# A change to a kernel

A Trainium2 kernel in raw Bass for eight cores. Each change is traced through the code before it is run; then its result is given, and at the end why.

## The inputs

From the reference program:

~~~python
kernel_name = 'mk_prb_d1_jaxref_1024_94cc3e'
def setup_inputs(seed: int = 0):
    np.random.seed(seed)
    _w = jnp.asarray
    def _L0_attn_setup():
        import jax, jax.numpy as jnp
        import numpy as np
        D_MODEL = 1024
        OMEGA_DIM = 64
        VQ_CODES = 256
        VQ_DIM = 64
        N_PARAMS = OMEGA_DIM * (OMEGA_DIM - 1) // 2
        TRIU_R, TRIU_C = np.triu_indices(OMEGA_DIM, k=1)
        RMS_EPS = 1e-06
        NORM_EPS = 1e-12
        def _normalize(v):
            n = jnp.linalg.norm(v, axis=-1, keepdims=True)
            return v / jnp.maximum(n, NORM_EPS)
        def _rmsnorm(x, w):
            ms = jnp.mean(x * x, axis=-1, keepdims=True)
            return x * jax.lax.rsqrt(ms + RMS_EPS) * w
        key = jax.random.key(seed)
        ks = jax.random.split(key, 12)
        B, L = (16, 4096)
        s = 0.02
        return {'x': jax.random.normal(ks[0], (B, L, D_MODEL), jnp.float32), 'omega_proj_w': jax.random.normal(ks[1], (N_PARAMS, D_MODEL), jnp.float32) * s, 'omega_proj_b': jnp.zeros((N_PARAMS,), jnp.float32), 'omega_out_w': jax.random.normal(ks[2], (D_MODEL, OMEGA_DIM), jnp.float32) * s, 'omega_out_b': jnp.zeros((D_MODEL,), jnp.float32), 'vq_proj_in_w': jax.random.normal(ks[3], (VQ_DIM, D_MODEL), jnp.float32) * s, 'vq_proj_in_b': jnp.zeros((VQ_DIM,), jnp.float32), 'vq_proj_out_w': jax.random.normal(ks[4], (D_MODEL, VQ_DIM), jnp.float32) * s, 'vq_proj_out_b': jnp.zeros((D_MODEL,), jnp.float32), 'codebook': jax.random.normal(ks[5], (VQ_CODES, VQ_DIM), jnp.float32), 'omega_mix': jnp.float32(0.1), 'vq_mix': jnp.float32(0.05), 'norm_w': jnp.ones((D_MODEL,), jnp.float32)}
    _L0_attn_in = _L0_attn_setup()
    def _L0_ffn_setup():
        import jax, jax.numpy as jnp
        import numpy as np
        def _binarize(w):
            alpha = jax.lax.stop_gradient(jnp.mean(jnp.abs(w), axis=1, keepdims=True))
            bw = alpha * jnp.sign(w)
            return w + jax.lax.stop_gradient(bw - w)
        key = jax.random.key(seed)
        k1, k2, k3, k4, k5 = jax.random.split(key, 5)
        D, H = (1024, 4096)
        x = jax.random.normal(k1, (64, 196, D), dtype=jnp.float32)
        w1 = jax.random.normal(k2, (H, D), dtype=jnp.float32) * 0.02
        b1 = jax.random.normal(k3, (H,), dtype=jnp.float32) * 0.02
        w2 = jax.random.normal(k4, (D, H), dtype=jnp.float32) * 0.02
        b2 = jax.random.normal(k5, (D,), dtype=jnp.float32) * 0.02
        return {'x': x, 'w1': w1, 'b1': b1, 'w2': w2, 'b2': b2}
    _L0_ffn_in = _L0_ffn_setup()
    _d = {
        "L0_attn_x": _L0_attn_in["x"],
        "L0_attn_omega_proj_w": _L0_attn_in["omega_proj_w"],
        "L0_attn_omega_proj_b": _L0_attn_in["omega_proj_b"],
        "L0_attn_omega_out_w": _L0_attn_in["omega_out_w"],
        "L0_attn_omega_out_b": _L0_attn_in["omega_out_b"],
        "L0_attn_vq_proj_in_w": _L0_attn_in["vq_proj_in_w"],
        "L0_attn_vq_proj_in_b": _L0_attn_in["vq_proj_in_b"],
        "L0_attn_vq_proj_out_w": _L0_attn_in["vq_proj_out_w"],
        "L0_attn_vq_proj_out_b": _L0_attn_in["vq_proj_out_b"],
        "L0_attn_codebook": _L0_attn_in["codebook"],
        "L0_attn_omega_mix": _L0_attn_in["omega_mix"],
        "L0_attn_vq_mix": _L0_attn_in["vq_mix"],
        "L0_attn_norm_w": _L0_attn_in["norm_w"],
        "L0_ffn_w1": _L0_ffn_in["w1"],
        "L0_ffn_b1": _L0_ffn_in["b1"],
        "L0_ffn_w2": _L0_ffn_in["w2"],
        "L0_ffn_b2": _L0_ffn_in["b2"],
    }
    _x0 = _d["L0_attn_x"]
    _d["L0_attn_x"] = jax.random.normal(jax.random.fold_in(jax.random.key(seed), 1), (16, 4096, 1024), dtype=_x0.dtype)
    del _x0
    return _d
~~~

## The kernel

This version passes the check below. Parts that the changes do not touch are left out, as marked.

~~~python
import dataclasses
import numpy as np
import concourse.bass as bass
import concourse.mybir as mybir
from concourse.bass_utils import run_bass_kernel_spmd
from contextlib import ExitStack
F32 = mybir.dt.float32
BF16 = mybir.dt.bfloat16
FP8 = mybir.dt.float8e4
ALU = mybir.AluOpType
AF = mybir.ActivationFunctionType
AX = mybir.AxisListType
B, L, D, H = 16, 4096, 1024, 4096
NCORE = 8
NB = B // NCORE
TCORE = NB * L
NGRP = TCORE // 128
NTILE = TCORE // 512
OD, VQN, VQD = 64, 256, 64
LN_EPS = 1e-5
RMS_EPS = 1e-6
NDEF = 4
LAG = 6
NOP = 35
PREP_O = {1: (8, 16), 2: (28, 32), 3: (32, 40), 4: (43, 51), 5: (54, 62)}
PREP_H = {2: (16, 28), 4: (40, 43), 5: (51, 54), 6: (62, 64)}
MEAN_AT = {2: 5, 6: 1}
TTR_O = {(2, 6): (0, 3), (2, 7): (3, 6), (3, 0): (30, 33),
         (6, 2): (0, 3), (6, 3): (3, 6), (6, 4): (6, 9), (6, 5): (9, 12), (6, 6): (12, 15), (6, 7): (15, 18)}
TTR_H = {3: (6, 30), 7: (18, 33)}
CHAIN_AT = {3: 1, 7: 0}
TR_AT = {3: (0,), 4: (1,), 5: (2,), 6: (3,)}
ALPHA_G = ((0, 2), (2, 4), (4, 6), (6, 8), (8, 10), (10, 12), (12, 16), (16, 20), (20, 24), (24, 28), (28, 32))
ALPHA_AT = {1: 0, 2: 1, 5: 2, 7: 3, 8: 4, 9: 5, 11: 6, 14: 7, 17: 8, 19: 9, 22: 10}
XN_AT = {0: 0, 5: 1, 14: 2, 21: 3}
SQ_AT = {8: 0, 15: 1, 22: 2, 29: 3}
LIE_AT = {3: 0, 10: 1, 17: 2, 24: 3}
def bc(ap, parts, free):
    return dataclasses.replace(ap, ap=[[0, parts]] + list(free))
def ramp_h1():
    order = []
    for i in range(32 + LAG):
        if i < 32:
            order.append((0, i))
        if i >= LAG:
            order.append((1, i - LAG))
    return order
RAMP = ramp_h1()
def z_order():
    order = []
    for t in range(NDEF, NTILE):
        order += [(t, j) for j in range(4)]
        if 9 <= t < 9 + NDEF:
            order += [(t - 9, j) for j in range(4)]
    return order
ZN = {tj: n for n, tj in enumerate(z_order())}
def rc(g):
    return 8 * (g // 4) + g % 4
def nmc(g):
    return rc(g) + 4
def h1_seq(t, m):
    if t < 2:
        return RAMP.index((t, m))
    return 32 * t + m
def signs_by(i):
    if i < LAG:
        return i + 4
    if i < 32:
        return LAG + 4 + (8 * (i - LAG)) // 5
    return signs_by(31) + (3 * (i - 31)) // 5
def group_of(i):
    return [a <= i < b for a, b in ALPHA_G].index(True)
def o2_bank(o):
    if o < 6:
        return (3, 4, 5, 6, 7, 2)[o]
    return 3 + o % 2
def build_program():
    nc = bass.Bass("TRN2", target_bir_lowering=False)
    def din(name, shape):
        return nc.dram_tensor(name, shape, F32, kind="ExternalInput").ap()
    x_h = din("x", [TCORE, D])
    out_h = nc.dram_tensor("out", [TCORE, D], F32, kind="ExternalOutput").ap()
    w1_h = din("w1t", [32, 128, D])
    w2_h = din("w2t", [32, 128, D])
    b1_h = din("b1c", [128, 32])
    b2_h = din("b2", [1, D])
    gam_h = din("gam", [1, D])
    opw_h = din("opwz", [32, 96, D])
    opb_h = din("opbz", [96, 32])
    vqw_h = din("vqw", [VQD, D])
    vqb_h = din("vqb", [VQD, 1])
    stack_h = din("owstack", [128, D])
    rows_h = din("obrows", [2, D])
    cbT_h = din("cbT", [VQD, VQN])
    cbz_h = din("cbz", [128, 2 * 128])
    mix_h = din("mix", [1, 2])
    eye_h = din("eyef", [128, 128])
    rev_h = din("rev", [1, VQN])
    ctx = ExitStack()
    def sb(name, shape, dtp):
        return ctx.enter_context(nc.sbuf_tensor(name, shape, dtp))
# ... lines 102 to 114 left out
    eyef = sb("eyef_s", [128, 128], F32)
    ones128 = sb("ones128", [128, 128], F32)
    eyeb = sb("eyeb", [128, 128], BF16)
    alpha1 = sb("alpha1", [128, 32], F32)
    b1c = sb("b1c_s", [128, 32], F32)
    konst = sb("konst", [128, 5], F32)
# ... lines 121 to 132 left out
    P = sb("P", [96, 32], F32)
# ... lines 134 to 142 left out
    U = sb("U", [64, 64], F32)
# ... lines 144 to 146 left out
    def over(base, name, shape, dtp, off):
        return nc.alloc_sbuf_tensor_at(name, shape, dtp, offset=nc.lookup_mloc(base).addr + off)
# ... lines 149 to 162 left out
    b2_rep = over(wreg, "b2_rep", [128, D], F32, 12288)
    wab = over(wreg, "wab", [128, 8 * 128], F32, 12288)
    KB = [ctx.enter_context(nc.psum_tensor(f"K{i}", [128, 512], F32)) for i in range(8)]
    def sem(name):
        return ctx.enter_context(nc.semaphore(name))
# ... lines 168 to 179 left out
    st_d = [sem(f"st_d{i}") for i in range(3)]
    pe_tr = sem("pe_tr"); dve_tr = sem("dve_tr"); act_tr = sem("act_tr"); act_eye = sem("act_eye")
    pe_h1 = sem("pe_h1"); pe_o2 = sem("pe_o2"); pe_al = sem("pe_al"); pe_a2 = sem("pe_a2")
    pe_lie = sem("pe_lie"); pe_g1 = sem("pe_g1"); pe_ch = sem("pe_ch"); pe_fin = sem("pe_fin")
    act_sgn = sem("act_sgn"); act_gelu = sem("act_gelu"); act_xh = sem("act_xh")
    act_xn = sem("act_xn"); act_sq = sem("act_sq"); act_xnb = sem("act_xnb")
    dve_init = sem("dve_init"); dve_red = sem("dve_red"); dve_al = sem("dve_al"); dve_mv = sem("dve_mv")
    dve_acc = sem("dve_acc"); dve_ev = sem("dve_ev")
    dve_y = sem("dve_y"); dve_pre = sem("dve_pre"); dve_z = sem("dve_z"); dve_hs = sem("dve_hs")
# ... lines 189 to 191 left out
    def xn_of(t):
        return xn_b if t == 1 else xn_a
    def g_of(t):
        return g1 if t == 1 else g0
    def xh_of(t):
        s = t if t < NDEF else NDEF
        return xh[:, 512 * s: 512 * (s + 1)]
    def ystage(t, j):
        if t < 2:
            return wslot(j)
        return zbuf[:, D * j: D * (j + 1)]
    def xslot(t, j):
        if t < NDEF:
            e = (4 * t + j) % 3
            return pring[:, D * e: D * (e + 1)]
        return zbuf[:, D * j: D * (j + 1)]
    def wslot(i):
        r = (0, 1, 4, 5)[i % 4]
        return wreg[:, D * r: D * (r + 1)]
    def w1slot(i):
        e = i % 8
        if e < 4:
            return wslot(e)
        if e < 6:
            return w1x[:, D * (e - 4): D * (e - 3)]
        return xbr[:, D * (e - 6): D * (e - 5)]
    def op_ring(e):
        return wslot(e)
    def pslot(g):
        if g == 3:
            return x0last[:, :]
        if 4 <= g < 8:
            return x1buf[:, D * (g - 4): D * (g - 3)]
        return pring[:, D * (g % 3): D * (g % 3 + 1)]
    def trbank(t, j, hf):
        n = 2 * j + hf
        return KB[(3, 4, 5, 0, 1, 2, 6, 7)[n]] if t == 0 else KB[3 + n % 3]
    def tr_by_act(t, j):
        return j == 2 if t == 0 else j % 2 == 1
    def tr_count(t, j, act):
        return sum(2 for tt in range(2) for jj in range(4) if (tt, jj) <= (t, j) and tr_by_act(tt, jj) == act)
    def rowbuf(t, j):
        if t < 2 and j >= 2:
            return xnb_x[:, D * (j - 2): D * (j - 1)]
        return xnb[:, D * (j % 2): D * (j % 2 + 1)]
    def p_landed(g):
        if 3 <= g < 8:
            return ld_q[g - 3], 16
        return ld_p[g % 3], 16 if g < 3 else 16 * ((g - 8) // 3 + 2)
    def sync_prog(sy):
        def prep_load(g):
            if 8 <= g < 11:
                sy.wait_ge(dve_acc, 8)
            elif g >= 11:
                sy.wait_ge(dve_acc, g - 2)
            sy.dma_start(out=pslot(g), in_=x_h[128 * g: 128 * (g + 1), :]).then_inc(p_landed(g)[0], 16)
        issued = {"x": 8}
        def prep_upto(last):
            for g in range(issued["x"], min(last + 1, NGRP)):
                prep_load(g)
            issued["x"] = max(issued["x"], last + 1)
        def xb_load(t, j):
            if 4 * t + j >= 10:
                sy.wait_ge(act_xnb, 4 * t + j - 1)
            else:
                sy.wait_ge(act_sgn, 32)
                sy.wait_ge(dve_red, 32)
            sy.dma_start(out=xbr[:, D * (j % 2): D * (j % 2 + 1)],
                         in_=x_h[512 * t + 128 * j: 512 * t + 128 * (j + 1), :]).then_inc(ld_xb[j % 2], 16)
        def w_load(i):
            if i < 32:
                if i >= 8:
                    sy.wait_ge(act_sgn, i - 7)
                    sy.wait_ge(dve_red, i - 7)
                sy.dma_start(out=w1slot(i), in_=w1_h[i, :, :]).then_inc(ld_w1[i % 8], 16)
            else:
                n = i - 7 if i < 36 else i - 3
                sy.wait_ge(act_sgn, n)
                sy.wait_ge(dve_red, n)
                sy.dma_start(out=wslot(i), in_=w2_h[i - 32, :, :]).then_inc(ld_w[i % 4], 16)
        def z_load(t, j):
            sy.wait_ge(st[j], 16 * t)
            sy.dma_start(out=zbuf[:, D * j: D * (j + 1)],
                         in_=x_h[512 * t + 128 * j: 512 * t + 128 * (j + 1), :]).then_inc(ld_z[j], 16)
        def turn(t, j):
            sy.wait_ge(act_xnb, 4 * t + j + 1)
            sy.wait_ge(pe_h1, 32 * t)
            sy.dma_start_transpose(out=xn_of(t)[:].rearrange("p (c q) -> p c q", c=8)[:, :, 128 * j: 128 * (j + 1)],
                                   in_=rowbuf(t, j)).then_inc(ld_tr[j], 16)
        def def_load(d, j):
            e = 4 * d + j
            if e >= 3:
                sy.wait_ge(st_d[e % 3], 16 * (e // 3))
            else:
                sy.wait_ge(dve_acc, NGRP)
            sy.dma_start(out=xslot(d, j),
                         in_=x_h[512 * d + 128 * j: 512 * d + 128 * (j + 1), :]).then_inc(ld_d[e % 3], 16)
        def op_load(b, i):
# ... lines 290 to 292 left out
            elif (e - 4) % NOP < 33:
                sy.wait_ge(dve_ttr, 33 * ((e - 4) // NOP) + (e - 4) % NOP + 1)
            else:
                sy.wait_ge(pe_fin, (e - 4) // NOP + 1)
            slot = op_ring(e)
# ... lines 298 to 301 left out
            elif i == 33:
                sy.dma_start(out=slot, in_=stack_h[:, :]).then_inc(ld_op[e % 4], 16)
            else:
                sy.dma_start(out=slot[0:2, :], in_=rows_h[:, :]).then_inc(ld_op[e % 4], 16)
        for g in range(4):
# ... lines 307 to 317 left out
        for t in range(1, NTILE):
# ... lines 319 to 323 left out
            if t in PREP_H:
                for g in range(*PREP_H[t]):
                    prep_upto(g + 3 if t == 2 else g + 2)
            if t >= NDEF:
                z_load(t, 3)
# ... lines 329 to 346 left out
            for u in range(8):
                if t in PREP_O and u < PREP_O[t][1] - PREP_O[t][0]:
                    prep_upto(PREP_O[t][0] + u + (3 if t == 1 else 2))
                if t >= 2 and t < NTILE - 1 and u == 0:
                    turn(t + 1, 2)
# ... lines 352 to 364 left out
    def gpsimd_prog(g):
        def rs(gg):
            c = gg % 4
            g.wait_ge(dve_mv, gg + 1)
            g.tensor_tensor(ve[:, c: c + 1], mv[:, 2 * c + 1: 2 * c + 2], konst[:, 0:1], ALU.add)
            g.tensor_tensor(ve[:, 4 + c: 5 + c], mv[:, 2 * c: 2 * c + 1], konst[:, 4:5], ALU.mult)
            g.drain()
            g.tensor_tensor(stt[:, rc(gg): rc(gg) + 1], ve[:, c: c + 1], konst[:, 1:2], ALU.pow)
            g.drain()
            g.tensor_tensor(stt[:, nmc(gg): nmc(gg) + 1], ve[:, 4 + c: 5 + c], stt[:, rc(gg): rc(gg) + 1],
                            ALU.mult).then_inc(pool_rs, 1)
        def r2(n):
            c = n % 4
            g.wait_ge(act_sq, n + 1)
            g.tensor_tensor(ve2[:, c: c + 1], ms[:, c: c + 1], konst[:, 2:3], ALU.add)
            g.drain()
            g.tensor_tensor(rstd2[:, c: c + 1], ve2[:, c: c + 1], konst[:, 1:2], ALU.pow).then_inc(pool_r2, 1)
        def store(t, j):
            if t < NDEF:
                g.wait_ge(dve_ev, 8 * t + 2 * j + 2)
            else:
                g.wait_ge(dve_y, 8 * (t - NDEF) + 2 * j + 2)
            g.dma_start(out=out_h[512 * t + 128 * j: 512 * t + 128 * (j + 1), :],
                        in_=ystage(t, j)).then_inc(st[j], 16)
        def store_def(d, j):
            e = 4 * d + j
            g.wait_ge(dve_z, ZN[(d, j)] + 1)
            g.wait_ge(st[j], 16 * (d + 1))
            g.dma_start(out=out_h[512 * d + 128 * j: 512 * d + 128 * (j + 1), :],
                        in_=xslot(d, j), accum_op=ALU.add).then_inc(st_d[e % 3], 16)
# ... lines 395 to 412 left out
        for t in range(1, NTILE):
# ... lines 414 to 431 left out
            for u in range(8):
                if t == 1 and u == 0:
                    store(0, 3)
                if u in (2, 4, 6):
                    store(t, u // 2 - 1)
                if t in CHAIN_AT and u == CHAIN_AT[t]:
                    g.wait_ge(dve_ch, 5 * (t // 4) + 1)
                    g.tensor_tensor(vqs[:, :], vqs[:, :], konst[0:1, 3:4], ALU.pow).then_inc(pool_vq, 1)
                if t in PREP_O and u < PREP_O[t][1] - PREP_O[t][0]:
                    rs(PREP_O[t][0] + u)
                if 9 <= t < 9 + NDEF and u in (2, 4, 6):
                    r2(ZN[(t - 9, u // 2 - 1)])
                    store_def(t - 9, u // 2 - 1)
        t = NTILE - 1
        for hf in range(2):
            g.wait_ge(dve_y, 8 * (t - NDEF) + 7 + hf)
            g.dma_start(out=out_h[512 * t + 384: 512 * t + 512, 512 * hf: 512 * hf + 512],
                        in_=ystage(t, 3)[:, 512 * hf: 512 * hf + 512]).then_inc(st[3], 16)
        for j in range(3):
            g.wait_ge(st[j], 16 * NTILE)
        g.wait_ge(st[3], 16 * NTILE + 16)
        for e in range(3):
            g.wait_ge(st_d[e], 16 * len(range(e, 4 * NDEF, 3)))
    def bc_cols(tl, col, n):
        a = tl[:, col: col + 1]
        return dataclasses.replace(a, ap=[list(a.ap[0]), [0, n]])
    def tensor_prog(t_):
        s1v = s1T[:].rearrange("p (m h c) -> p m h c", h=128, c=8)
        def tr(t, j):
            t_.wait_ge(act_xnb, 4 * t + j + 1)
            b = rowbuf(t, j)
            for hf in range(2):
                n = 2 * j + hf
                if t == 1 and n >= 3:
                    jj = (n - 3) // 2
                    if tr_by_act(1, jj):
                        t_.wait_ge(act_tr, tr_count(1, jj, True) - 1 + (n - 3) % 2)
                    else:
                        t_.wait_ge(dve_tr, tr_count(1, jj, False) - 1 + (n - 3) % 2)
                bank = trbank(t, j, hf)
                for c in range(4):
                    mm = t_.matmul(bank[:, 128 * c: 128 * (c + 1)], b[:, 512 * hf + 128 * c: 512 * hf + 128 * (c + 1)],
                                   eyeb[:, :], start=True, stop=True)
                mm.then_inc(pe_tr, 1)
        def h1(t, m):
            q = h1_seq(t, m)
            if q >= 3:
                t_.wait_ge(act_gelu, q - 2)
            if t == 0:
                t_.wait_ge(act_sgn, m + 1)
            bank = KB[q % 3]
            src = xn_of(t)
            if m == 0 and t < 2:
                t_.wait_ge(dve_tr, tr_count(t, 3, False))
                t_.wait_ge(act_tr, tr_count(t, 3, True))
            if m == 0 and t >= 2:
                for j in range(4):
                    t_.wait_ge(ld_tr[j], 16 * (t - 1))
            for c in range(8):
                mm = t_.matmul(bank[:, :], s1v[:, m, :, c],
                               src[:, 512 * c: 512 * (c + 1)], start=(c == 0), stop=(c == 7))
            mm.then_inc(pe_h1, 1)
        def o2_unit(t, u):
            o = 8 * t + u
            j, hf = u // 2, u % 2
            gsrc = g_of(t)
            if o < 8:
                t_.wait_ge(dve_ev, o - 5)
            else:
                t_.wait_ge(dve_ev, o - 1)
            bank = KB[o2_bank(o)]
            for k in range(32):
                if u == 0:
                    t_.wait_ge(act_gelu, h1_seq(t, k) + 1)
                mm = t_.matmul(bank[:, :], gsrc[:, 512 * k + 128 * j: 512 * k + 128 * (j + 1)],
                               s2T[:, D * k + 512 * hf: D * k + 512 * (hf + 1)],
                               start=(k == 0), stop=(k == 31))
            mm.then_inc(pe_o2, 1)
        def lie(t, j):
            n = ZN[(t, j)]
            if n >= 1:
                t_.wait_ge(dve_pre, n)
            if t == 7 and j == 0:
                t_.wait_ge(dve_hm, 2)
            t_.wait_ge(act_xh, t + 1)
            t_.wait_ge(dve_mb, t // 8 + 1)
            w = xh_of(t)[0:65, 128 * j: 128 * (j + 1)]
            M = Mb[t // 8]
            t_.matmul(KB[5][:, :], w, M[0:65, 0:512], start=True, stop=True)
            t_.matmul(KB[6][:, :], w, M[0:65, 512:1024], start=True, stop=True).then_inc(pe_lie, 1)
        def mean_rows(b):
            t_.wait_ge(dve_hs, b + 1)
            if b == 1:
                t_.wait_ge(dve_pre, ZN[(6, 3)] + 1)
            t_.matmul(KB[5][:, :], ones128[:, :], acc[:, 0:512], start=True, stop=True)
            t_.matmul(KB[6][:, :], ones128[:, :], acc[:, 512:1024], start=True, stop=True).then_inc(pe_g1, 1)
        def chain(b, step):
            mb = KB[7]
            if step == 0:
                t_.wait_ge(dve_par, b + 1)
                if b == 0:
                    t_.wait_ge(ld_late, 32)
                t_.matmul(mb[0:64, 0:32], eyef[0:96, 64:128], P[0:96, :], start=True, stop=True)
                for v in range(2):
                    t_.matmul(mb[0:128, 64 + v: 65 + v], cbT[0:64, 128 * v: 128 * (v + 1)], vqc[0:64, 0:1],
                              start=True, stop=True)
                t_.matmul(mb[0:1, 66:67], vqc[0:64, 0:1], vqc[0:64, 0:1],
                          start=True, stop=True).then_inc(pe_ch, 1)
            if step == 1:
                t_.wait_ge(dve_ch, 5 * b + 2)
                t_.matmul(mb[0:64, 128:192], U[0:64, 0:64], eyef[0:64, 0:64], start=True, stop=True)
                t_.matmul(mb[0:1, 256:384], sc_c[:, 0:1], eyef[:, :], start=True, stop=True)
                t_.matmul(mb[0:1, 384:512], sc_c[:, 1:2], eyef[:, :],
                          start=True, stop=True).then_inc(pe_ch, 1)
            if step == 2:
                t_.wait_ge(dve_ch, 5 * b + 3)
                t_.matmul(mb[0:64, 192:256], omg[0:64, 0:64], omg[0:64, 0:64], start=True, stop=True)
                t_.matmul(mb[0:128, 68:69], rowS[0:1, 0:128], ones128[0:1, 0:1], start=True, stop=True)
                t_.matmul(mb[0:128, 69:70], rowS[0:1, 128:256], ones128[0:1, 0:1],
                          start=True, stop=True).then_inc(pe_ch, 1)
            if step == 3:
                t_.wait_ge(dve_ch, 5 * b + 4)
                t_.matmul(mb[0:64, 0:64], om2[0:64, 0:64], omg[0:64, 0:64], start=True, stop=True)
                t_.matmul(mb[0:128, 72:73], cbz[:, 0:128], ohc[:, 0:1], start=True, stop=False)
                t_.matmul(mb[0:128, 72:73], cbz[:, 128:256], ohc[:, 1:2],
                          start=False, stop=True).then_inc(pe_ch, 1)
            if step == 4:
                t_.wait_ge(dve_ch, 5 * b + 5)
                for i in (33, 34):
                    e = NOP * b + i
                    t_.wait_ge(ld_op[e % 4], 16 * (e // 4 + 1))
                if b == 1:
                    t_.wait_ge(dve_pre, ZN[(7, 3)] + 1)
                sk = op_ring(NOP * b + 33)
                rw = op_ring(NOP * b + 34)
                for hf in range(2):
                    s = slice(512 * hf, 512 * hf + 512)
                    t_.matmul(KB[5 + hf][0:65, :], km1[:, 0:65], sk[:, s], start=True, stop=False)
                    mm = t_.matmul(KB[5 + hf][0:65, :], km2[0:2, 0:65], rw[0:2, s], start=False, stop=True)
                mm.then_inc(pe_fin, 1)
        t_.wait_ge(dve_init, 2)
        t_.wait_ge(act_eye, 1)
        for j in range(4):
            tr(0, j)
        for i in range(32 + LAG):
            for j in TR_AT.get(i, ()):
                tr(1, j)
            if i < 32:
                h1(0, i)
            if i in ALPHA_AT:
                q = ALPHA_AT[i]
                a, b = ALPHA_G[q]
                t_.wait_ge(dve_red, b)
                if q >= 2:
                    t_.wait_ge(dve_al, q - 1)
                for w in range(a, b):
                    e = w % 8
                    mm = t_.matmul(KB[6 + q % 2][:, w - a: w - a + 1], wab[:, 128 * e: 128 * (e + 1)], ones128[:, 0:1],
                                   start=True, stop=True)
                mm.then_inc(pe_al, 1)
            if i >= LAG:
                h1(1, i - LAG)
        t_.wait_ge(dve_al, len(ALPHA_G))
        for k in range(32):
            t_.wait_ge(act_sgn, 33 + k)
            for o in range(5):
                j, hf = o // 2, o % 2
                mm = t_.matmul(KB[o2_bank(o)][:, :], g0[:, 512 * k + 128 * j: 512 * k + 128 * (j + 1)],
                               s2T[:, D * k + 512 * hf: D * k + 512 * (hf + 1)],
                               start=(k == 0), stop=(k == 31))
                if k == 31:
                    mm.then_inc(pe_o2, 1)
        t_.wait_ge(act_gelu, 64)
        for k in range(32):
            if k == 16:
                t_.wait_ge(dve_red, 64)
                t_.matmul(KB[0][:, :], ones128[:, :], wreg[:, 2048:2560], start=True, stop=True)
                t_.matmul(KB[1][:, :], ones128[:, :], wreg[:, 2560:3072], start=True, stop=True).then_inc(pe_a2, 1)
            mm = t_.matmul(KB[2][:, :], g0[:, 512 * k + 256: 512 * k + 384],
                           s2T[:, D * k + 512: D * k + 1024], start=(k == 0), stop=(k == 31))
        mm.then_inc(pe_o2, 1)
        o2_unit(0, 6)
        o2_unit(0, 7)
        for u in range(8):
            o2_unit(1, u)
        for t in range(2, NTILE):
            for m in range(32):
                if t == 2 and m < 3:
                    t_.wait_ge(dve_ev, 6)
                h1(t, m)
                if t >= NDEF and m in LIE_AT:
                    lie(t, LIE_AT[m])
            for u in range(8):
                if t in MEAN_AT and u == MEAN_AT[t]:
                    mean_rows(t // 4)
                if t in CHAIN_AT and 0 <= u - CHAIN_AT[t] < 5:
                    chain(t // 4, u - CHAIN_AT[t])
                if 9 <= t < 9 + NDEF and u % 2 == 1:
                    lie(t - 9, u // 2)
                o2_unit(t, u)
    def vector_prog(v):
        done = {"acc": 0}
        def stats(g):
            x = pslot(g)
            s = st6[:, 12 * (g % 2): 12 * (g % 2 + 1)]
            c = g % 4
            v.wait_ge(*p_landed(g))
            v.bn_stats(s[:, 0:6], x[:, 0:512])
            v.bn_stats(s[:, 6:12], x[:, 512:1024])
            v.drain()
            if g >= 4:
                v.wait_ge(pool_rs, g - 3)
            v.bn_aggr(mv[:, 2 * c: 2 * c + 2], s).then_inc(dve_mv, 1)
        def accum(g):
            v.wait_ge(pool_rs, g + 1)
            if g % 32 == 0:
                v.tensor_scalar(acc[:], pslot(g), stt[:, rc(g): rc(g) + 1], None, ALU.mult).then_inc(dve_acc, 1)
            else:
                v.scalar_tensor_tensor(acc[:], pslot(g), stt[:, rc(g): rc(g) + 1], acc[:],
                                       ALU.mult, ALU.add).then_inc(dve_acc, 1)
            v.drain()
        def accum_to(last):
            for g in range(done["acc"], last + 1):
                accum(g)
            done["acc"] = last + 1
        def prep(g):
            stats(g)
            accum_to(g - 1)
        def red(i):
            v.wait_ge(ld_w1[i % 8], 16 * (i // 8 + 1))
            if i >= 8:
                v.wait_ge(pe_al, group_of(i - 8) + 1)
            v.tensor_reduce(wab[:, 128 * (i % 8): 128 * (i % 8 + 1)],
                            w1slot(i).rearrange("p (h c) -> p h c", c=8),
                            axis=AX.X, op=ALU.add, apply_absolute_value=True).then_inc(dve_red, 1)
        def alpha(q):
            a, b = ALPHA_G[q]
            v.wait_ge(pe_al, q + 1)
            v.tensor_scalar(alpha1[:, a: b], KB[6 + q % 2][:, 0: b - a], 1.0 / D, None,
                            ALU.mult).then_inc(dve_al, 1)
        def copy_tr(t, j):
            for hf in range(2):
                v.wait_ge(pe_tr, 8 * t + 2 * j + hf + 1)
                v.tensor_copy(xn_of(t)[:].rearrange("p (c q) -> p c q", c=8)[:, 4 * hf: 4 * hf + 4, 128 * j: 128 * (j + 1)],
                              trbank(t, j, hf)[:, :].rearrange("p (c q) -> p c q", c=4)).then_inc(dve_tr, 1)
        def w2abs(kp):
            i = 32 + 2 * kp
            v.wait_ge(ld_w[i % 4], 16 * ((i - 32) // 4 + 1))
            v.wait_ge(ld_w[i % 4 + 1], 16 * ((i - 32) // 4 + 1))
            if kp == 0:
                lo, n, dst = 0, 2, 3
            elif kp % 2 == 0:
                lo, n, dst = 0, 3, 3
            else:
                lo, n, dst = 3, 3, 2
            v.tensor_reduce(wreg[:, D * dst: D * (dst + 1)],
                            wreg[:, D * lo: D * (lo + n)].rearrange("p (r d) -> p d r", r=n),
                            axis=AX.X, op=ALU.add, apply_absolute_value=True).then_inc(dve_red, 2)
            v.drain()
        def ev(o):
            t, u = o // 8, o % 8
            j, hf = u // 2, u % 2
            v.wait_ge(pe_o2, o + 1)
            s = slice(512 * hf, 512 * hf + 512)
            if t < NDEF:
                if t in (1, 3) and hf == 0:
                    v.wait_ge(st[j], 16 * t)
                dst = ystage(t, j)[:, s]
            else:
                dst = tmp[:, 512 * (o % 2): 512 * (o % 2 + 1)]
            v.scalar_tensor_tensor(dst, KB[o2_bank(o)][:, :], 1.0, alpha2[:, s],
                                   ALU.mult, ALU.mult).then_inc(dve_ev, 1)
        def add_z(o):
            t, u = o // 8, o % 8
            j, hf = u // 2, u % 2
            if t >= NDEF:
                zz = zbuf[:, D * j + 512 * hf: D * j + 512 * hf + 512]
                v.tensor_tensor(zz, zz, tmp[:, 512 * (o % 2): 512 * (o % 2 + 1)], ALU.add).then_inc(dve_y, 1)
        def pre(n):
            v.wait_ge(act_xn, n + 1)
            v.wait_ge(pe_lie, n + 1)
            b = D * (n % 2)
            v.tensor_tensor(preb[:, b: b + 512], preb[:, b: b + 512], KB[5][:, :], ALU.add)
            v.tensor_tensor(preb[:, b + 512: b + D], preb[:, b + 512: b + D], KB[6][:, :],
                            ALU.add).then_inc(dve_pre, 1)
        def fin(t, j):
            n = ZN[(t, j)]
            pb = preb[:, D * (n % 2): D * (n % 2 + 1)]
            xs = xslot(t, j)
            v.wait_ge(pool_r2, n + 1)
            if n == 0:
                v.wait_ge(ld_gb, 32)
            v.scalar_tensor_tensor(pb, pb, rstd2[:, n % 4: n % 4 + 1], gamma_rep[:], ALU.mult, ALU.mult)
            v.drain()
            v.tensor_tensor(xs, xs, pb, ALU.add)
            v.drain()
            v.tensor_tensor(xs, xs, b2_rep[:], ALU.add).then_inc(dve_z, 1)
        def hsum(b):
            v.tensor_reduce(nmrs[:, :], stt[:, 64 * b: 64 * (b + 1)].rearrange(
                "p (t a j) -> p t a j", a=2, j=4)[:, :, 1, :], axis=AX.XY, op=ALU.add)
            v.drain()
            v.tensor_scalar(acc[:], acc[:], nmrs[:, 0:1], None, ALU.add).then_inc(dve_hs, 1)
        def hm(b):
            v.wait_ge(pe_g1, b + 1)
            v.tensor_scalar(acc[:, 0:512], KB[5][:, :], 1.0 / L, None, ALU.mult)
            v.tensor_scalar(acc[:, 512:1024], KB[6][:, :], 1.0 / L, None, ALU.mult).then_inc(dve_hm, 1)
            v.drain()
        def ttr(b, i):
            e = NOP * b + i
            r = op_ring(e)
            v.wait_ge(ld_op[e % 4], 16 * (e // 4 + 1))
            n = 96 if i < 32 else 64
            dst = P[:, i: i + 1] if i < 32 else vqc[:, 0:1]
            v.scalar_tensor_tensor(r[0:n, :], r[0:n, :], 1.0, acc[0:n, :], ALU.mult, ALU.mult,
                                   accum_out=dst).then_inc(dve_ttr, 1)
        def params(b):
            v.drain()
            if b == 0:
                v.wait_ge(ld_small, 96)
            v.tensor_tensor(P[:, :], P[:, :], opb_s[:, :], ALU.add)
            v.tensor_tensor(vqc[:, :], vqc[:, :], vqb_s[:, :], ALU.add).then_inc(dve_par, 1)
        def cb_norm():
            v.wait_ge(ld_small, 96)
            for u in range(2):
                cc = v.scalar_tensor_tensor(tmp[:, 0:64], cbz[:, 128 * u + 64: 128 * u + 128], 1.0,
                                            cbz[:, 128 * u + 64: 128 * u + 128],
                                            ALU.mult, ALU.mult, accum_out=cbn[:, u: u + 1])
                v.drain()
            cc.then_inc(dve_cbn, 1)
        def cb_norm_inv():
            v.wait_ge(pool_cbn, 1)
            v.tensor_scalar_max(cbn[:, :], cbn[:, :], 1e-12)
            v.drain()
            v.reciprocal(cbn[:, :], cbn[:, :])
            v.drain()
        def chain(b, step):
            mb = KB[7]
            if step < 4:
                v.wait_ge(pe_ch, 4 * b + step + 1)
# ... lines 771 to 775 left out
            if step == 1:
# ... lines 777 to 782 left out
                v.drain()
                v.tensor_scalar(rowS[:, :], mb[0:1, 256:512], vqn[:, 0:1], None, ALU.mult)
                v.drain()
                v.reduce_max(mx[:, :], rowS[:, :], axis=AX.X)
# ... lines 787 to 790 left out
                v.drain()
                v.tensor_scalar(rowS[:, :], rev[:, :], mx[:, 0:1], None, ALU.is_equal).then_inc(dve_ch, 1)
            if step == 2:
                v.tensor_copy(om2[:, :], mb[0:64, 192:256])
                v.scalar_tensor_tensor(gt[:, :], mb[0:64, 192:256], -0.5, gt[:, :], ALU.mult, ALU.add)
                v.tensor_copy(ohc[:, :], mb[:, 68:70]).then_inc(dve_ch, 1)
            if step == 3:
                v.drain()
                v.scalar_tensor_tensor(gt[:, :], mb[0:64, 0:64], 1.0 / 6.0, gt[:, :], ALU.mult, ALU.add)
                v.drain()
                v.tensor_scalar(km1[0:64, 0:64], gt[:, :], mixr[0:64, 0:1], None, ALU.mult)
                v.tensor_scalar(km1[64:128, 64:65], mb[64:128, 72:73], mixr[64:128, 1:2], None,
                                ALU.mult).then_inc(dve_ch, 1)
            if step == 4:
                v.wait_ge(pe_fin, b + 1)
                v.tensor_copy(Mb[b][0:65, 0:512], KB[5][0:65, :])
                v.tensor_copy(Mb[b][0:65, 512:1024], KB[6][0:65, :]).then_inc(dve_mb, 1)
        v.memset(konst[:, 0:1], LN_EPS)
        v.memset(konst[:, 1:2], -0.5)
        v.memset(konst[:, 2:3], RMS_EPS)
        v.memset(konst[:, 4:5], -1.0)
        v.drain()
        v.memset(konst[:, 3:4], 0.5).then_inc(dve_init, 1)
        v.memset(ones128[:], 1.0)
        v.memset(km1[:], 0.0)
        v.memset(km2[:], 0.0)
        v.memset(xh[64:65, :], 1.0)
        v.drain()
        v.memset(nmrs[:], 0.0).then_inc(dve_init, 1)
        for g in range(4):
            stats(g)
        copy_tr(0, 0)
        copy_tr(0, 1)
        copy_tr(0, 3)
        red(0)
        red(1)
        stats(4)
        stats(5)
        alpha(0)
        red(2)
        red(3)
        stats(6)
        stats(7)
        alpha(1)
        red(4)
        red(5)
        copy_tr(1, 0)
        red(6)
        alpha(2)
        red(7)
        copy_tr(1, 2)
        red(8)
        red(9)
        alpha(3)
        accum(0)
        red(10)
        red(11)
        alpha(4)
        accum(1)
        for q in range(6, 11):
            for i in range(*ALPHA_G[q]):
                red(i)
            alpha(q - 1)
            if q < 9:
                accum(2 * q - 10)
                accum(2 * q - 9)
        done["acc"] = 8
        alpha(10)
        v.drain()
        for kp in range(16):
            w2abs(kp)
        v.wait_ge(pe_a2, 1)
        v.tensor_scalar(alpha2[:, 0:512], KB[0][:, :], 1.0 / H, None, ALU.mult)
        v.tensor_scalar(alpha2[:, 512:1024], KB[1][:, :], 1.0 / H, None, ALU.mult)
        v.drain()
        for o in range(7):
            ev(o)
        for t in range(1, NTILE):
            if t >= 2:
                ev(8 * t - 1)
                v.drain()
                add_z(8 * t - 1)
                if 9 <= t - 1 < 9 + NDEF:
                    fin(t - 10, 3)
            if t == 2:
                for g in range(*PREP_H[2]):
                    prep(g)
            if t == 3:
                cb_norm()
                for i in range(*TTR_H[3]):
                    ttr(0, i)
                cb_norm_inv()
            if t >= NDEF:
                for j in range(4):
                    if t in PREP_H and j < PREP_H[t][1] - PREP_H[t][0]:
# ... lines 886 to 898 left out
            for u in range(8):
# ... lines 900 to 910 left out
                if t == 3 and u == 0:
                    params(0)
                if t in CHAIN_AT and 0 <= u - CHAIN_AT[t] < 5:
                    chain(t // 4, u - CHAIN_AT[t])
                if t in PREP_O and u < PREP_O[t][1] - PREP_O[t][0]:
                    prep(PREP_O[t][0] + u)
# ... lines 917 to 928 left out
    def scalar_prog(s):
        def sgn(i):
            if i < 32:
                s.wait_ge(ld_w1[i % 8], 16 * (i // 8 + 1))
            else:
                s.wait_ge(ld_w[i % 4], 16 * ((i - 32) // 4 + 1))
            dst = s1T[:, D * i: D * (i + 1)] if i < 32 else s2T[:, D * (i - 32): D * (i - 31)]
            src = w1slot(i) if i < 32 else wslot(i)
            if i == 40:
                s.wait_ge(dve_acc, 8)
            s.activation(dst, src, AF.Sign, saturate=False).then_inc(act_sgn, 1)
        def gelu(t, m):
            q = h1_seq(t, m)
            s.wait_ge(pe_h1, q + 1)
            if t == 0 and m in [a for a, b in ALPHA_G]:
                s.wait_ge(dve_al, group_of(m) + 1)
            if t == 1 and m == 24:
                s.wait_ge(dve_red, 32)
            if t == 0 and m == 0:
                s.wait_ge(ld_b1, 16)
            s.activation(g_of(t)[:, 512 * m: 512 * (m + 1)], KB[q % 3][:, :], AF.Gelu,
                         bias=b1c[:, m: m + 1], scale=alpha1[:, m: m + 1]).then_inc(act_gelu, 1)
        def rows(t, j):
            n = 4 * t + j
            if t < 2:
                src = pslot(n)
            else:
                src = xbr[:, D * (j % 2): D * (j % 2 + 1)]
                s.wait_ge(ld_xb[j % 2], 16 * (2 * (t - 2) + j // 2 + 1))
            s.wait_ge(pool_rs, n + 1)
            if t == 1:
                s.wait_ge(pe_tr, 2 * j + 2)
            if n in (8, 9):
                s.wait_ge(pe_tr, 2 * (n - 4) + 2)
            if n >= 10:
                s.wait_ge(ld_tr[(n - 2) % 4], 16 * ((n - 2) // 4 - 1))
            s.activation(rowbuf(t, j), src, AF.Identity, bias=stt[:, nmc(n): nmc(n) + 1],
                         scale=stt[:, rc(n): rc(n) + 1]).then_inc(act_xnb, 1)
        def copy_tr(t, j):
            for hf in range(2):
                s.wait_ge(pe_tr, 8 * t + 2 * j + hf + 1)
                s.activation(xn_of(t)[:].rearrange("p (c q) -> p c q", c=8)[:, 4 * hf: 4 * hf + 4, 128 * j: 128 * (j + 1)],
                             trbank(t, j, hf)[:, :].rearrange("p (c q) -> p c q", c=4),
                             AF.Identity).then_inc(act_tr, 1)
        def head(t):
            if t < 2:
                s.wait_ge(dve_tr, tr_count(t, 3, False))
                s.wait_ge(act_tr, tr_count(t, 3, True))
            else:
                for j in range(4):
                    s.wait_ge(ld_tr[j], 16 * (t - 1))
            if t > NDEF:
                s.wait_ge(pe_lie, ZN[(t - 1, 3)] + 1)
            s.activation(xh_of(t)[0:64, :], xn_of(t)[0:64, 0:512], AF.Identity).then_inc(act_xh, 1)
        def xn(t, j):
            n = ZN[(t, j)]
            gg = 4 * t + j
            if t < NDEF:
                e = 4 * t + j
                s.wait_ge(ld_d[e % 3], 16 * (e // 3 + 1))
            else:
                s.wait_ge(ld_z[j], 16 * (t - NDEF + 1))
                s.wait_ge(pool_rs, gg + 1)
            if n >= 2:
                s.wait_ge(dve_z, n - 1)
            s.activation(preb[:, D * (n % 2): D * (n % 2 + 1)], xslot(t, j), AF.Identity,
                         bias=stt[:, nmc(gg): nmc(gg) + 1],
                         scale=stt[:, rc(gg): rc(gg) + 1]).then_inc(act_xn, 1)
        def sq(t, j):
            n = ZN[(t, j)]
            s.wait_ge(dve_pre, n + 1)
            if n >= 4:
                s.wait_ge(pool_r2, n - 3)
            s.drain()
            s.activation(junk[:, :], preb[:, D * (n % 2): D * (n % 2 + 1)], AF.Square, scale=1.0 / 32.0,
                         accum_out=ms[:, n % 4: n % 4 + 1]).then_inc(act_sq, 1)
        s.wait_ge(dve_init, 1)
        s.activation(ms[:, 0:1], konst[:, 0:1], AF.Square)
        s.wait_ge(ld_eye, 16)
        s.activation(eyeb[:], eyef[:], AF.Identity).then_inc(act_eye, 1)
        rows(0, 0)
        sgn(0)
        for j in range(1, 4):
            rows(0, j)
        copy_tr(0, 2)
        for i in range(1, 4):
            sgn(i)
        rows(1, 0)
        for i in range(32 + LAG):
            for w in range(signs_by(i - 1) if i else 4, signs_by(i)):
                sgn(w)
            if i < 32:
                gelu(0, i)
            if i < 3:
                rows(1, i + 1)
            if i in (3, 5):
                copy_tr(1, i - 2)
            if i == 7:
                head(0)
            if i >= LAG:
                gelu(1, i - LAG)
            if i == LAG + 1:
                head(1)
        for w in range(signs_by(31 + LAG), 64):
            sgn(w)
        for j in range(4):
            rows(2, j)
        for t in range(2, NTILE):
            head(t)
            for m in range(32):
                if t >= NDEF and m in XN_AT:
                    xn(t, XN_AT[m])
                gelu(t, m)
                if t >= NDEF and m in SQ_AT:
                    sq(t, SQ_AT[m])
            if t < NTILE - 1:
                rows(t + 1, 0)
                rows(t + 1, 1)
            if 9 <= t < 9 + NDEF:
                xn(t - 9, 0)
                xn(t - 9, 1)
            if t < NTILE - 1:
                rows(t + 1, 2)
                rows(t + 1, 3)
            if 9 <= t < 9 + NDEF:
                d = t - 9
                sq(d, 0)
                xn(d, 2)
                sq(d, 1)
                xn(d, 3)
# ... lines 1059 to 1062 left out
        def _(eng):
            tensor_prog(eng)
        @block.vector
        def _(eng):
            vector_prog(eng)
        @block.scalar
        def _(eng):
            scalar_prog(eng)
        @block.sync
        def _(eng):
            sync_prog(eng)
        @block.gpsimd
        def _(eng):
            gpsimd_prog(eng)
    return nc, ctx
def _lay_upper(rows, width):
    r, c = np.triu_indices(OD, k=1)
    full = np.zeros((OD, OD, width), dtype=np.float32)
    full[r, c] = rows.reshape(OD * (OD - 1) // 2, width)
    outp = np.zeros((32, 96, width), dtype=np.float32)
    outp[:, 0:64] = full[:, 32:64].transpose(1, 0, 2)
    outp[:, 64:96] = full[0:32, 0:32].transpose(1, 0, 2)
    return outp
def kernel(**inputs):
    def f32(key):
        return np.ascontiguousarray(np.asarray(inputs[key], dtype=np.float32))
# ... lines 1089 to 1123 left out
~~~

## The check

Each version is built for the chip and then run in the instruction-level simulator with its race detector on. The run must end, and the outputs must be finite and agree with the reference within bounds. A version can fail by a data race, a semaphore race, a deadlock, NaN or inf, wrong values, a read of memory that it has not written, or a refusal by the build. The simulator fills memory that was never written with NaN and refuses most reads of bytes that still belong to an earlier tile. The race detector takes semaphore waits and drains, with what follows from them, as order. Queue order serves between TensorE's matmuls and transposes, except in the row-tile case below; on another engine it does not order a compute instruction's write after an earlier compute instruction's read, whatever the distance. It also counts as data races, when nothing orders them, two engines on one PSUM bank and 32-partition quadrant, reads included; two matmuls from different row tiles of one tiling mode into one bank and quadrant; and two Pool instructions in which different Q7 cores both read or both write the same 16 partitions, the cores being counted from each operand's start partition. A wait on an engine's compute instruction covers its earlier compute instructions. Most reads of SBUF or PSUM bytes last written under another tensor's name are refused, padding included.

## Change 1, to the kernel above

~~~diff
--- before.py
+++ after.py
@@ -20,7 +20,7 @@
 LN_EPS = 1e-5
 RMS_EPS = 1e-6
 NDEF = 4
-LAG = 6
+LAG = 7
 NOP = 35
 PREP_O = {1: (8, 16), 2: (28, 32), 3: (32, 40), 4: (43, 51), 5: (54, 62)}
 PREP_H = {2: (16, 28), 4: (40, 43), 5: (51, 54), 6: (62, 64)}
@@ -28,10 +28,10 @@
 TTR_O = {(2, 6): (0, 3), (2, 7): (3, 6), (3, 0): (30, 33),
          (6, 2): (0, 3), (6, 3): (3, 6), (6, 4): (6, 9), (6, 5): (9, 12), (6, 6): (12, 15), (6, 7): (15, 18)}
 TTR_H = {3: (6, 30), 7: (18, 33)}
-CHAIN_AT = {3: 1, 7: 0}
-TR_AT = {3: (0,), 4: (1,), 5: (2,), 6: (3,)}
+CHAIN_AT = {3: 1, 7: 1}
+TR_AT = {4: (0,), 5: (1,), 6: (2,), 7: (3,)}
 ALPHA_G = ((0, 2), (2, 4), (4, 6), (6, 8), (8, 10), (10, 12), (12, 16), (16, 20), (20, 24), (24, 28), (28, 32))
-ALPHA_AT = {1: 0, 2: 1, 5: 2, 7: 3, 8: 4, 9: 5, 11: 6, 14: 7, 17: 8, 19: 9, 22: 10}
+ALPHA_AT = {1: 0, 3: 1, 6: 2, 7: 3, 8: 4, 9: 5, 11: 6, 14: 7, 17: 8, 19: 9, 22: 10}
 XN_AT = {0: 0, 5: 1, 14: 2, 21: 3}
 SQ_AT = {8: 0, 15: 1, 22: 2, 29: 3}
 LIE_AT = {3: 0, 10: 1, 17: 2, 24: 3}
@@ -66,7 +66,7 @@
     if i < LAG:
         return i + 4
     if i < 32:
-        return LAG + 4 + (8 * (i - LAG)) // 5
+        return LAG + 3 + (8 * (i - LAG)) // 5
     return signs_by(31) + (3 * (i - 31)) // 5
 def group_of(i):
     return [a <= i < b for a, b in ALPHA_G].index(True)
@@ -225,7 +225,7 @@
         return pring[:, D * (g % 3): D * (g % 3 + 1)]
     def trbank(t, j, hf):
         n = 2 * j + hf
-        return KB[(3, 4, 5, 0, 1, 2, 6, 7)[n]] if t == 0 else KB[3 + n % 3]
+        return KB[(3, 4, 5, 0, 1, 2, 6, 7)[n]] if t == 0 else KB[(3, 4, 5, 7)[n % 4]]
     def tr_by_act(t, j):
         return j == 2 if t == 0 else j % 2 == 1
     def tr_count(t, j, act):
@@ -462,12 +462,11 @@
             b = rowbuf(t, j)
             for hf in range(2):
                 n = 2 * j + hf
-                if t == 1 and n >= 3:
-                    jj = (n - 3) // 2
-                    if tr_by_act(1, jj):
-                        t_.wait_ge(act_tr, tr_count(1, jj, True) - 1 + (n - 3) % 2)
+                if t == 1 and j >= 2:
+                    if tr_by_act(1, j - 2):
+                        t_.wait_ge(act_tr, tr_count(1, j - 2, True) - 1 + hf)
                     else:
-                        t_.wait_ge(dve_tr, tr_count(1, jj, False) - 1 + (n - 3) % 2)
+                        t_.wait_ge(dve_tr, tr_count(1, j - 2, False) - 1 + hf)
                 bank = trbank(t, j, hf)
                 for c in range(4):
                     mm = t_.matmul(bank[:, 128 * c: 128 * (c + 1)], b[:, 512 * hf + 128 * c: 512 * hf + 128 * (c + 1)],
@@ -586,7 +585,7 @@
                     t_.wait_ge(dve_al, q - 1)
                 for w in range(a, b):
                     e = w % 8
-                    mm = t_.matmul(KB[6 + q % 2][:, w - a: w - a + 1], wab[:, 128 * e: 128 * (e + 1)], ones128[:, 0:1],
+                    mm = t_.matmul(KB[6][:, 4 * (q % 2) + w - a: 4 * (q % 2) + w - a + 1], wab[:, 128 * e: 128 * (e + 1)], ones128[:, 0:1],
                                    start=True, stop=True)
                 mm.then_inc(pe_al, 1)
             if i >= LAG:
@@ -667,7 +666,7 @@
         def alpha(q):
             a, b = ALPHA_G[q]
             v.wait_ge(pe_al, q + 1)
-            v.tensor_scalar(alpha1[:, a: b], KB[6 + q % 2][:, 0: b - a], 1.0 / D, None,
+            v.tensor_scalar(alpha1[:, a: b], KB[6][:, 4 * (q % 2): 4 * (q % 2) + b - a], 1.0 / D, None,
                             ALU.mult).then_inc(dve_al, 1)
         def copy_tr(t, j):
             for hf in range(2):
@@ -825,32 +824,35 @@
         red(0)
         red(1)
         stats(4)
+        alpha(0)
         stats(5)
-        alpha(0)
         red(2)
         red(3)
         stats(6)
+        alpha(1)
         stats(7)
-        alpha(1)
+        copy_tr(1, 0)
         red(4)
         red(5)
-        copy_tr(1, 0)
+        copy_tr(1, 2)
+        alpha(2)
         red(6)
-        alpha(2)
         red(7)
-        copy_tr(1, 2)
         red(8)
+        alpha(3)
         red(9)
-        alpha(3)
+        alpha(4)
         accum(0)
         red(10)
         red(11)
-        alpha(4)
         accum(1)
         for q in range(6, 11):
             for i in range(*ALPHA_G[q]):
                 red(i)
-            alpha(q - 1)
+                if i == 12:
+                    alpha(5)
+            if q > 6:
+                alpha(q - 1)
             if q < 9:
                 accum(2 * q - 10)
                 accum(2 * q - 9)
@@ -1013,17 +1015,16 @@
         copy_tr(0, 2)
         for i in range(1, 4):
             sgn(i)
-        rows(1, 0)
         for i in range(32 + LAG):
             for w in range(signs_by(i - 1) if i else 4, signs_by(i)):
                 sgn(w)
             if i < 32:
                 gelu(0, i)
-            if i < 3:
-                rows(1, i + 1)
-            if i in (3, 5):
-                copy_tr(1, i - 2)
-            if i == 7:
+            if i < 4:
+                rows(1, i)
+            if i in (4, 6):
+                copy_tr(1, i - 3)
+            if i == 8:
                 head(0)
             if i >= LAG:
                 gelu(1, i - LAG)
~~~

### Trace

1. Hunks in order:
 - `LAG` 6→7: `RAMP`, `h1_seq`, `signs_by`, and the PE and ACT loops of length `32 + LAG`.
 - `CHAIN_AT[7]` 0→1: the steps of `chain(1, ·)`, and Pool's `vqs` step.
 - `TR_AT`: tile 1 transposes move to i = 4..7.
 - `ALPHA_AT`: group 1 moves to i=3, group 2 to i=6.
 - `signs_by`: the middle term is `LAG + 3`, so still 10.
 - `trbank` for t=1: four banks K3, K4, K5, K7.
 - `tr`: its waits move to the copy two j's back.
 - Alpha matmuls and `alpha(q)`: from banks K6/K7 to K6 only, columns `4 * (q % 2)`.
 - Vector ramp: alphas, `copy_tr`, `stats` and reds reordered.
 - Scalar ramp: `rows(1, ·)`, `copy_tr`, `head(0)` shifted.

2. `LAG`. `RAMP`: (0,0..6) are q 0..6; for i≥7, (0,i) is q=2i−7 and (1,i−7) is q=2i−6. PE issues `h1(0,i)` then `h1(1,i-LAG)`, and ACT issues its gelus in the same order. Bank q%3 waits `act_gelu, q - 2`, so the gelu of q−3 has read it. Consistent.

3. `signs_by`: 4..10 for i=0..6; 10 at 7; 11 at 8; 24 at 16; 34 at 22; 48 at 31; 52 at 38. `h1(0,i)` needs i+1 signs. At i=7 it needs 8 against 10, at i=31 it needs 32 against 48. The tail loop runs `signs_by(31 + LAG)`=52..63. All 64 are covered once.

4. Start of the ramp, is there a deadlock? `gelu(0,0)` needs dve_al 1. `alpha(0)` comes after `red(1)` and `stats(4)` and needs pe_al 1, issued at PE i=1. `gelu(0,2)` needs `alpha(1)`, issued at PE i=3, where `h1(0,3)` needs only gelu 1. DVE `copy_tr(1,0)` needs `tr(1,0)` at PE i=4, whose `rows(1,0)` follows `gelu(0,0)`. `gelu(0,4)` needs `alpha(2)`, group 2 at PE i=6: `h1(0,6)` needs 4 gelus, (0,0)..(0,3), all before it; dve_red 6 precedes the DVE's `copy_tr(1,2)`. `gelu(0,6)` needs group 3 at PE i=7: `tr(1,3)` needs the copy of (1,1) on ACT at i=4, and `h1(0,7)` needs gelu 5, which is (0,4). No cycle appears here.

5. Later ramp. `gelu(0,12)` needs `alpha(6)` after `red(19)`; `w_load(19)` needs act_sgn 12 and dve_red 12, met at ACT i=9. `gelu(0,28)` needs `alpha(10)`, from group 10 at i=22, with `red(31)` needing act_sgn 24 (i=16). `sgn(40)` at i=27 waits `dve_acc, 8`, reached after `accum(7)` in the q=8 pass. No deadlock in the printed lines; the Sync order of ramp loads is left out.

6. Transpose banks. t=1 uses K3,K4 / K5,K7 / K3,K4 / K5,K7. K7 was read by DVE `copy_tr(0,3)`; `h1(0,0)` waits dve_tr 6 before `tr(1,1)`. For j=2 the waits are dve_tr 7 and 8, for j=3 act_tr 3 and 4: exactly the copies of j−2 in the same banks. K7 no longer carries alphas. `h1(1,0)` waits dve_tr 10 and act_tr 6 before the o2 groups take the banks. Ordered.

7. K6 is now shared by consecutive alpha groups. The Trainium skill (PSUM) says two engines in one bank and quadrant collide even at disjoint columns, so `alpha(q-1)`, a DVE read of K6, must be ordered before the PE write of group q. Both span all 128 partitions. PE waits `dve_red, b` and `dve_al, q - 1`, the latter covering only `alpha(q-2)`. Does something else cover `alpha(q-1)`? DVE order against red(b−1):
 - q=1: `alpha(0)` before `red(3)`.
 - q=2: `alpha(1)` before `red(5)`.
 - q=3: `alpha(2)` before `red(7)`.
 - q=4: `alpha(3)` before `red(9)`.
 - q=5: `alpha(4)` before `red(11)`.
 - q=6: `alpha(5)` inside, after `red(12)`, before `red(15)`.
 The dve_red wait covers these six.

8. For q=7 the DVE does `red(16)`..`red(19)`, then `alpha(6)`; dve_red 20 comes before that read. Another path exists: at PE i=14, `h1(0,14)` has q=21 and waits act_gelu 19, so q≤18 is done. `gelu(0,12)` is q=17 and waited `dve_al` 7, i.e. `alpha(6)`. Ordered through ACT.

9. For q=8 the DVE does `red(20)`..`red(23)`, then `alpha(7)` reading K6 columns 4..7. PE i=17 issues `h1(0,17)`, q=27, wait act_gelu 25, so q 0..24 are done; q=24 is (1,8). The gelu that waits for `alpha(7)` is `gelu(0,16)` (dve_al 8), q=25, the 26th. It falls one short. Group 8 then waits dve_red 24, met at `red(23)`, and dve_al 7, which is `alpha(6)`. `h1(1,10)` comes after the alphas.

10. Could another chain close q=8? `act_sgn, 18` covers signs by i=13, and the loads behind them ask at most dve_red 11. The earliest load needing a red after `alpha(7)`, which is `red(24)`, is `w_load(32)`, whose sign runs at i=22. The earlier `h1(1,9)` asks only act_gelu 24. No printed wait orders the `alpha(7)` read of K6 before group 8's matmul writes into K6.

11. q=9 at i=19: `h1(0,19)` has q=31 and waits act_gelu 29; `gelu(0,20)`, which waits for `alpha(8)`, is q=33. `alpha(8)` follows `red(27)` while PE asks dve_red 28. Same gap. q=10 at i=22: act_gelu 35 against `gelu(0,24)` at q=41, and `alpha(9)` follows `red(31)`. Same gap.

12. Remaining places: `rows(1,j)` keeps its pool_rs and `pe_tr, 2 * j + 2` waits, and stats 4..7 precede the needs. `chain(1, ·)` at u=1..5 of tile 7 is shifted alike on PE, DVE and Pool; `lie(8, ·)` waits dve_mb 2. Part of vector `chain` is left out, but its counts do not change.

13. Weighing: the ramp shows no cycle, and the transpose banks close. The K6 sharing is ordered for groups 1..7 and lacks an order for 8, 9 and 10, where TensorE writes and VectorE reads one bank and quadrant. The detector judges by semaphore order, so the first expected report is K6 at group 8 against `alpha(7)`: a PSUM bank data race.

Verdict before the run: it fails with a data race (chance of passing: 9 in 100).

### Result

The version failed with a data race.

~~~text
PsumBankConflict: PSUM bank conflict (core 0): PE WRITE(K6) and the earlier DVE READ(K6) both use PSUM bank 6, partitions 0-31, and nothing orders them: the earlier instruction is DVE instruction #82 and engine PE is only synchronized with DVE instructions through #81.
Prior Instruction I-10180 : DVE TensorScalarPtr out=[dt.float32@alpha1_set+16:[[32, 128], [1, 4]]] in=[dt.float32@K6_set+4:[[512, 128], [1, 4]], 0.0009765625] op0=AluOpType.mult reverse0=False op1=AluOpType.bypass reverse1=False apply_transpose=False is_tensor_scalar_addr=False is_scalar_tensor_tensor=False is_tensor_tensor_scan=False negate_second_output=False  update:S[dve_al]++1
Current Instruction I-448 :  PE Matmult out=[dt.float32@K6_set:[[512, 128], [1, 1]]] in=[dt.float32@ones128_set:[[128, 128], [1, 1]], dt.float32@wab_59_set+512:[[1024, 128], [1, 128]]] start_tensor_calc=True stop_tensor_calc=True tile_size=(128, 128) tile_position=(0, 0) 
~~~

## Trying a fix

Steps 9 to 11 found this. In the message, DVE #82 is `alpha(7)`: `alpha1` column 16, K6 columns 4..7. The PE write is group 8's first matmul: K6 column 0, `wab` offset 512, so w=20. PE is synchronized only through DVE #81, `red(23)`, one instruction short.

~~~diff
--- before.py
+++ after.py
@@ -582,6 +582,6 @@
                 a, b = ALPHA_G[q]
                 t_.wait_ge(dve_red, b)
-                if q >= 2:
-                    t_.wait_ge(dve_al, q - 1)
+                if q >= 1:
+                    t_.wait_ge(dve_al, q)
                 for w in range(a, b):
                     e = w % 8
~~~

Each group q now waits for `alpha(q-1)`, so the K6 read precedes the next write for groups 8, 9 and 10 too. The stronger wait makes no cycle: `alpha(q-1)` needs only groups already issued, and on the DVE it stands before or directly after the last `red` that `dve_red, b` demands. The remaining risk is a second fault in the shifted ramp or tile 7 chain, partly behind left-out lines; the printed orders close. Chance of passing: 85 in 100.

The patched version passed the check.

The pass confirms the order the patch supplies at group 8, in the simulator only; the patched version was not run on a chip. It cures the fault and keeps the single bank and split columns, giving up the one-group lag of reads at groups 8 to 10. "so w=20" needs more than the offset: w=4, 12, 20 and 28 share that slot, and the waits single out 20. "Each group q now waits" excepts group 0, by `if q >= 1`.

## Why change 1 failed

The check counts a PSUM conflict per bank and 32-partition quadrant, and the Trainium skill's PSUM page adds that disjoint columns collide too, so the column split protects nothing. Before the change, bank alternation did: group 8's previous reader in its bank was `alpha(6)`, which `dve_al, q - 1` covers. By that page an overlap on a chip raises `PSUM_COLLISION` and mostly corrupts the read, here `alpha1`; no run shows whether the two overlap in time.

The trace in hindsight. The forecast of the failure was right, and step 9 named the pair.

Step 10's numbers are loose: `act_sgn` 18 is already reached at i=12, since `signs_by(12)` is 18, and `w_load(17)` asks `dve_red` 10, which its "at most dve_red 11" only bounds. The gelu wait reaches further: (1,8) runs at i=15, after sign 21, whose load asks 14. All are below the 25 that `red(24)` would need, so its conclusion stands. Step 2's formula for tile 1, q=2i−6, holds only up to i=31; from i=32 it is q=i+25, which no alpha group's ordering uses.

Step 11's gaps at groups 9 and 10 follow from the code but were not reported; the patched version closes both with the same wait. Steps 5 and 12 left the Sync ramp loads and part of vector `chain` open; the pass shows no fault there.

To carry over. When two PSUM banks used in turn are merged into one, recount the order for every group: where a wait allowed the reader to lag by one group, the immediately preceding read must now be ordered against the write, by that wait or by another chain, if the two share a 32-partition quadrant, even if the columns are disjoint.
